# A change to a kernel

A Trainium2 kernel in Tile. Each change is traced through the code before it is run; then its result is given, and at the end why.

## The inputs

From the reference program:

~~~python
kernel_name = 'mk_conv_preact_d2_conv_nchw48_42d280'
~~~

The reference program's inputs, by name, type and shape:

~~~text
x: float32 [1, 48, 256, 256]
L0_conv_w_qkv: float32 [144, 48]
L0_conv_w_dw: float32 [144, 1, 3, 3]
L0_conv_temperature: float32 [8, 1, 1]
L0_conv_w_proj: float32 [48, 48]
L1_conv_Ws: float32 [3, 64, 64]
L1_conv_Hs: float32 [3, 64, 64]
L1_conv_Cs: float32 [3, 48, 48]
~~~

## The kernel

This version passes the check below. Parts that the changes do not touch are left out, as marked.

~~~python
from contextlib import ExitStack
import concourse.bass as bass
import concourse.tile as tile
from concourse import mybir
from concourse._compat import with_exitstack
from concourse.masks import make_identity
F32 = mybir.dt.float32
F32R = mybir.dt.float32r
AF = mybir.ActivationFunctionType
ALU = mybir.AluOpType
AX = mybir.AxisListType
PSUM = bass.MemoryType.PSUM
DRAM = bass.MemoryType.DRAM
C = 48
H = W = 256
HALF = H // 2
P2 = 2 * C
KS = 4
KK = KS * KS
NH = 8
HD = C * KK // NH
NT = (H // KS) * (W // KS)
NBORDER = (H // KS + 2) * (W // KS + 2) - NT
EPS = 1e-5
TMAX = 60.0
CH = 7
CR = 9
HC = 3 * C // NH
NP1 = CH * HC
PX = W // KS
# ... lines 31 to 33 left out
GROUPS = [(0, H0), (H0, NH)]
NOT = 3
TP = 256
T3 = 3
WS = 64
# ... lines 39 to 54 left out
):
    nc = tc.nc
    xc = x.rearrange("b c y x -> (b c) y x")
    oc = out.rearrange("b c y x -> (b c) y x")
    const = ctx.enter_context(tc.tile_pool(name="const", bufs=1))
    dram = ctx.enter_context(tc.tile_pool(name="dram", bufs=1, space=DRAM))
    TR = 2 * CR * KS + (CH - 1) * CR * KS
    CN = CR * PX
    t1 = [dram.tile([(h1 - h0) * HC, TR, W + 2], F32, name=f"t1_{h0}") for h0, h1 in GROUPS]
    qkv = [dram.tile([3, CH, HC * KK, CN + PX], F32, name=f"qkv{h}") for h in range(NH)]
    os_ = dram.tile([NT // TP, C * KK, TP], F32, name="os_")
    x1s = dram.tile([C, H, W], F32, name="x1s")
    ident = const.tile([128, 128], F32, name="ident")
    make_identity(nc, ident)
    ones = const.tile([C, 128], F32, name="ones")
    nc.vector.memset(ones, 1.0)
    gm = const.tile([P2, P2], F32, name="gm")
    nc.scalar.dma_start(out=gm, in_=gmat)
    wq = const.tile([P2, 2 * M0], F32, name="wq")
    nc.vector.memset(wq, 0.0)
    wr = const.tile([64 + C, M1], F32, name="wr")
    wp = const.tile([P2, P2], F32, name="wp")
    nc.vector.memset(wp, 0.0)
    for s in range(2):
        r = slice(s * C, (s + 1) * C)
        for h in range(NH if s == 0 else H0):
            o = s * M0 + h * HC if h < H0 else (h - H0) * HC
            nc.scalar.dma_start(
                out=(wq[r] if h < H0 else wr[0:C])[:, o : o + HC].rearrange("c (z e) -> c z e", z=3),
                in_=w_qkvT.rearrange("c (z h e) -> h c z e", z=3, h=NH)[h],
            )
        nc.scalar.dma_start(out=wp[r, r], in_=w_projT)
    dwt = const.tile([NP1, NH, 9], F32, name="dwt")
    dws = w_dw.rearrange("(z h e) i a b -> z e h (i a b)", z=3, h=NH)
    for z in range(3):
        for j in range(CH):
            p = j * HC + z * 6
            nc.sync.dma_start(out=dwt[p : p + 6], in_=dws[z])
    tb = const.tile([1, NH], F32, name="tb")
    nc.scalar.dma_start(out=tb, in_=temp.rearrange("h a b -> (a b) h"))
    tabs = const.tile([1, 2], F32, name="tabs")
    nc.vector.tensor_reduce(tabs[:, 0:1], tb, AX.X, ALU.max)
    nc.vector.tensor_reduce(tabs[:, 1:2], tb, AX.X, ALU.min, negate=True)
    tlarge = const.tile([1, 1], F32, name="tlarge")
    nc.vector.tensor_reduce(tlarge, tabs, AX.X, ALU.max)
    large = const.tile([1, 1], mybir.dt.int32, name="large")
    nc.vector.tensor_single_scalar(large, tlarge, TMAX, ALU.is_gt)
    nmx = const.tile([128, NH * NT // 128], F32, name="nmx")
    nc.vector.memset(nmx, 0.0)
    mean0 = const.tile([P2, 1], F32, name="mean0")
    rstd0 = const.tile([P2, 1], F32, name="rstd0")
    mean1 = const.tile([P2, 1], F32, name="mean1")
    rstd1 = const.tile([P2, 1], F32, name="rstd1")
    bias = const.tile([128, 2], F32, name="bias")
    same = const.tile([NP1, NP1], F32, name="same")
    nmul = const.tile([NP1, NH], F32, name="nmul")
    nadd = const.tile([NP1, 1], F32, name="nadd")
    def group_stats(st, mean, rstd, pool, pspool):
        mv = pool.tile([P2, 2], F32, name="mv")
        nc.vector.bn_aggr(mv, st.rearrange("p n s -> p (n s)"))
        pm = pspool.tile([P2, 1], F32, name="pm", tag="pstat")
        nc.tensor.matmul(pm, lhsT=gm, rhs=mv[:, 0:1], start=True, stop=True)
        nc.vector.tensor_copy(mean, pm)
        d = pool.tile([P2, 1], F32, name="gsd")
        nc.vector.tensor_sub(d, mv[:, 0:1], mean)
        e = pool.tile([P2, 1], F32, name="gse")
        nc.vector.scalar_tensor_tensor(e, d, d, mv[:, 1:2], ALU.mult, ALU.add)
        pv = pspool.tile([P2, 1], F32, name="pv", tag="pstat")
        nc.tensor.matmul(pv, lhsT=gm, rhs=e, start=True, stop=True)
        f = pool.tile([P2, 1], F32, name="gsf")
        nc.vector.tensor_scalar_add(f, pv, EPS)
        g = pool.tile([P2, 1], F32, name="gsg")
        nc.scalar.activation(g, f, AF.Sqrt)
        nc.vector.reciprocal(rstd, g)
        return mv, e
    def pointwise(ps, dst, xs, on_vector=False):
        nc.tensor.matmul(ps[: 2 * M0], lhsT=wq, rhs=xs.rearrange("p a b -> p (a b)"), start=True, stop=True)
        src = ps[: 2 * M0].rearrange("p (a b) -> p a b", a=2)
        dst = dst[:, :, 1 : W + 1]
        if on_vector:
            nc.vector.tensor_scalar_add(dst, src, bias[: 2 * M0, 0:1])
        else:
            nc.scalar.activation(dst, src, AF.Identity, bias=bias[: 2 * M0, 0:1])
    def both_halves(t, y, n, base=0):
        return [t[:, base + s * HALF + y : base + s * HALF + y + n, :] for s in range(2)]
    class Strip:
        def __init__(self, j):
            self.j = j
        def load(self):
            self.xs = cv.tile([64 + C, 2, W], F32, name="xs", bufs=3)
            for s, rows in enumerate(both_halves(xc, 2 * self.j, 2)):
                nc.sync.dma_start(out=self.xs[s * 64 : s * 64 + C], in_=rows)
        def run(self, ps):
            self.ot = ots[self.j % len(ots)]
            for s in range(2):
# ... lines 150 to 159 left out
        def store(self):
            for s, rows in enumerate(both_halves(t1[1], 2 * self.j, 2, base=1)):
                nc.sync.dma_start(out=rows, in_=self.ot[:, 2 * s : 2 * s + 2, :])
    class Depthwise:
        def __init__(self, h, r, pool=None):
            self.h, self.r = h, r
            self.pool, self.bufs = (pool, 4) if pool else (cv, 1)
        def load(self, engs=None):
            g = [i for i, (h0, h1) in enumerate(GROUPS) if h0 <= self.h < h1][0]
            c0 = (self.h - GROUPS[g][0]) * HC
            self.pad = self.pool.tile([NP1, KS + 2, W + 2], F32, name="pad", bufs=2 * self.bufs)
            rows = t1[g][c0 : c0 + HC, self.r * KS : self.r * KS + CH * CR * KS, :]
            rows = rows.rearrange("c (j y) x -> j c y x", j=CH)[:, :, : KS + 2, :]
            if engs:
                for j in range(CH):
                    engs[j % len(engs)].dma_start(out=self.pad[j * HC : (j + 1) * HC], in_=rows[j])
            else:
                nc.sync.dma_start(out=self.pad, in_=rows)
        def first(self):
            self.acc = self.pool.tile([NP1, KS, W], F32, name="acc", bufs=2)
            nc.scalar.mul(self.acc, self.pad[:, 0:KS, 0:W], dwt[:, self.h, 0:1])
        def taps_on_tensor(self, diag, ps):
            for i in range(2):
                for tap in range(9):
# ... lines 184 to 193 left out
        def tap(self, tap):
            dy, dx = divmod(tap, 3)
            nc.vector.scalar_tensor_tensor(
                self.acc,
                self.pad[:, dy : dy + KS, dx : dx + W],
                dwt[:, self.h, tap : tap + 1],
                self.acc,
                ALU.mult,
                ALU.add,
            )
        def square(self):
            self.sq = self.pool.tile([NP1, KS, W], F32, name="sq", tag="t4" if self.bufs == 1 else "sq", bufs=self.bufs)
            nc.scalar.activation(self.sq, self.acc, AF.Square)
        def reduce(self):
            self.ss = self.pool.tile([NP1, PX], F32, name="ss", bufs=self.bufs)
            nc.vector.tensor_reduce(self.ss, self.sq.rearrange("p a (x b) -> p x a b", b=KS), AX.XY, ALU.add)
        def norm(self):
            self.pn = one.tile([NP1, PX], F32, name="pn", tag="one")
            nc.tensor.matmul(self.pn, lhsT=same, rhs=self.ss, start=True, stop=True)
        def root(self, on_scalar=False):
            n = self.pool.tile([NP1, PX], F32, name="n", bufs=2)
            nc.vector.tensor_scalar_max(n, self.pn, 1e-24)
            y = self.pool.tile([NP1, PX], F32, name="y", bufs=2)
# ... lines 217 to 225 left out
            z = self.pool.tile([NP1, PX], F32, name="z", bufs=self.bufs)
# ... lines 227 to 232 left out
        def scale(self):
            self.o = self.pool.tile([NP1, KK, PX], F32, name="o", bufs=self.bufs)
            nc.vector.tensor_tensor(
                self.o.rearrange("p (a b) x -> p a b x", a=KS),
                self.acc.rearrange("p a (x b) -> p a b x", b=KS),
                self.y.rearrange("p (u v x) -> p u v x", u=1, v=1).to_broadcast([NP1, KS, KS, PX]),
                ALU.mult,
            )
        def high(self):
            self.oh = self.pool.tile([NP1, KK, PX], F32R, name="oh", bufs=self.bufs)
            nc.scalar.copy(self.oh, self.o)
        def low(self, eng=nc.vector):
            self.ol = self.pool.tile([NP1, KK, PX], F32R, name="ol", tag="t4", bufs=self.bufs)
            eng.tensor_sub(self.ol, self.o, self.oh.bitcast(F32))
        def store(self, parts=(0, 1, 2), eng=nc.gpsimd):
            px = slice(self.r * PX, (self.r + 1) * PX)
            for i in parts:
                eng.dma_start(
                    out=qkv[self.h][i].rearrange("j (c k) n -> (j c) k n", k=KK)[:, :, px],
                    in_=self.o if i == 2 else (self.ol if i else self.oh).bitcast(F32),
                )
    NB = NT // 128
    G = 2
    NM = NT // 512
    def load(to, src, n0, n1, eng=nc.sync):
        n = n0
        while n < n1:
            j = min(n // CN, CH - 1)
            m = min(n1, (j + 1) * CN if j < CH - 1 else NT)
            eng.dma_start(out=to[:, n - n0 : m - n0], in_=src[j, :, n - j * CN : m - j * CN])
            n = m
    def load_keys(kt, h, m, eng=nc.sync):
        col = m * 512, (m + 1) * 512
        k0, k1 = (qkv[h][i, :, HD : 2 * HD] for i in range(2))
        to = kt.bitcast(F32)
        load(to[0:HD, 0, :], k0, *col, eng)
        load(to[HD:128, 0, :], k1[:, 0:32], *col, eng)
        load(to[0:64, 1, :], k1[:, 32:], *col, eng)
        load(to[64:128, 1, :], k1[:, 32:], *col, eng)
    def load_queries(qt, h, g):
        col = g * 256, (g + 1) * 256
        to = qt.bitcast(F32)
        for i in range(2):
            qi = qkv[h][i, :, 0:HD]
            load(to[0:HD, i, :], qi, *col)
            load(to[HD:128, i, :], qi[:, 0:32], *col)
            load(to[i * 64 : (i + 1) * 64, 2, :], qi[:, 32:], *col)
    def logits(ps, qt, kts, q0, j):
        for i in range(2):
            for r in range(3):
                nc.tensor.matmul(
                    ps[:, i, :],
                    lhsT=qt[:, r, q0 : q0 + 128],
                    rhs=kts[2 * j + i][:, r // 2, :],
                    start=(r == 0),
                    stop=(r == 2),
                )
    def depthwise_all(h):
        rows = [Depthwise(h, r) for r in range(CR + 1)]
        rows[0].load()
        for i, d in enumerate(rows):
            if i < CR:
                rows[i + 1].load()
            d.first()
            for t in range(1, 9):
                d.tap(t)
            for f in (d.square, d.reduce, d.norm, d.root, d.scale, d.high, d.low, d.store):
                f()
    def depthwise_first():
        with tc.tile_pool(name="dg", bufs=1) as dg, tc.tile_pool(name="dps", bufs=3, space=PSUM) as dps:
            diag = dg.tile([NP1, 9, NP1], F32, name="diag")
# ... lines 304 to 307 left out
            def taps(r):
                if r in on_tensor:
                    rows[r].taps_on_tensor(diag, dps.tile([NP1, 2, 512], F32, name="dps"))
                else:
                    rows[r].first()
                    for t in range(1, 9):
                        rows[r].tap(t)
# ... lines 315 to 338 left out
    with tc.tile_pool(name="xn", bufs=1) as xnp, tc.tile_pool(name="cst", bufs=1) as cst, tc.tile_pool(
        name="nps", bufs=2, space=PSUM
    ) as nps, tc.tile_pool(name="pw", bufs=4, space=PSUM) as pw:
        zr = cst.tile([128, W + 2], F32, name="zr")
        nc.gpsimd.memset(zr, 0.0)
        for (h0, h1), t in zip(GROUPS, t1):
            for y in (0, H + 1):
                nc.gpsimd.dma_start(out=t[:, y, :], in_=zr[: (h1 - h0) * HC])
        xr = xnp.tile([P2, HALF, W], F32, name="xr")
        parts = [16] * 7 + [8, 4, 4]
        st0 = cst.tile([P2, HALF * W // 512, 6], F32, name="st0")
        for i, LR in enumerate(parts):
            j = sum(parts[:i])
            for s in range(2):
                eng = nc.sync if s == 0 else nc.scalar
                eng.dma_start(
                    out=xr[s * C : (s + 1) * C, j : j + LR, :], in_=xc[:, s * HALF + j : s * HALF + j + LR, :]
                )
            for i in range(0, LR, 2):
                nc.vector.bn_stats(st0[:, (j + i) // 2, :], xr[:, j + i : j + i + 2, :].rearrange("p a b -> p (a b)"))
        group_stats(st0, mean0, rstd0, cst, nps)
        nc.vector.tensor_scalar_mul(wq, wq, rstd0)
        nc.vector.tensor_scalar_mul(wr[0:C], wr[0:C], rstd0[0:C])
        nc.gpsimd.dma_start(out=wr[64 : 64 + C], in_=wr[0:C])
        for g, (w, k) in enumerate(((wq, P2), (wr, C))):
            m = w.shape[1]
            pb = nps.tile([128, 1], F32, name="pb0", tag="pstat")
            nc.tensor.matmul(pb[:m], lhsT=w[:k], rhs=mean0[:k], start=True, stop=True)
            nc.vector.tensor_scalar_mul(bias[:m, g : g + 1], pb[:m], -1.0)
        pick = cst.tile([2 * CH, NP1], F32, name="pick")
# ... lines 369 to 375 left out
        pk = nps.tile([NP1, NP1], F32, name="pk", bufs=1)
        nc.tensor.matmul(pk, lhsT=pick, rhs=pick, start=True, stop=True)
        nc.vector.tensor_copy(same, pk)
        row = cst.tile([1, NH + 1, NP1], F32, name="row")
        rv = row.rearrange("u i (j z c) -> u i j z c", j=CH, z=3)
# ... lines 381 to 387 left out
        pr = nps.tile([NP1, NH + 1], F32, name="pr", bufs=1)
        for i in range(NH + 1):
            nc.tensor.matmul(pr[:, i : i + 1], lhsT=row[:, i, :], rhs=ones[0:1, 0:1], start=True, stop=True)
        nc.vector.tensor_copy(nmul, pr[:, :NH])
        nc.vector.tensor_copy(nadd, pr[:, NH : NH + 1])
        OR = 8
        for y in range(0, HALF, OR):
            ot = xnp.tile([2 * M0, OR, W + 2], F32, name="ot0", bufs=4)
            nc.gpsimd.memset(ot[:, :, 0:1], 0.0)
            nc.gpsimd.memset(ot[:, :, W + 1 : W + 2], 0.0)
            for i in range(0, OR, 2):
                ps = pw.tile([128, 512], F32, name="pw")
                pointwise(ps, ot[:, i : i + 2, :], xr[:, y + i : y + i + 2, :], on_vector=(i // 2 % 2 == 1))
            for s, rows in enumerate(both_halves(t1[0], y, OR, base=1)):
                nc.sync.dma_start(out=rows, in_=ot[s * M0 : (s + 1) * M0])
    attention = ExitStack()
    cv = attention.enter_context(tc.tile_pool(name="cv", bufs=1))
    one = attention.enter_context(tc.tile_pool(name="one", bufs=2, space=PSUM))
    ots = [cv.tile([M1, 4, W + 2], F32, name=f"ot{i}") for i in range(NOT)]
    for t in ots:
        nc.gpsimd.memset(t[:, :, 0:1], 0.0)
        nc.gpsimd.memset(t[:, :, W + 1 : W + 2], 0.0)
    depthwise_first()
    with tc.If(nc.values_load(large) > 0):
        with tc.tile_pool(name="sps", bufs=2, space=PSUM) as sps:
            for j in range(HALF // 2):
                w = Strip(j)
                w.load()
                w.run(sps.tile([128, 2, 512], F32, name="sps"))
# ... lines 417 to 419 left out
        with tc.tile_pool(name="mk", bufs=NM) as mk, tc.tile_pool(name="mq", bufs=2) as mq, tc.tile_pool(
            name="mps", bufs=2, space=PSUM
        ) as mps:
            for h in range(NH):
                kts = []
                for m in range(NM):
                    kt = mk.tile([128, 2, 512], F32R, name="mkt")
                    load_keys(kt, h, m)
                    kts.append(kt)
                for nb in range(NB):
                    if nb % 2 == 0:
                        qt = mq.tile([128, 3, 256], F32R, name="mqt")
                        load_queries(qt, h, nb // 2)
                    mx = mq.tile([128, 4], F32, name="mx")
                    for j in range(4):
                        ps = mps.tile([128, 2, 512], F32, name="mps")
                        logits(ps, qt, kts, nb % 2 * 128, j)
                        cut = mq.tile([128, 1024], F32, name="cut")
# ... lines 438 to 442 left out
    with tc.tile_pool(name="ahead", bufs=2) as ah, tc.tile_pool(name="ae", bufs=3) as ae, tc.tile_pool(
        name="asm", bufs=6
    ) as asm, tc.tile_pool(name="ao", bufs=1) as ao, tc.tile_pool(name="big", bufs=3, space=PSUM) as big:
        MB = 8
        NK = NB // MB
        NG = NB // G
        keys, queries, values, oaccs = {}, {}, {}, {}
        def load_key(h, m, eng=nc.sync):
            keys[h, m] = ah.tile([128, 2, 512], F32R, name="kt", bufs=14)
            load_keys(keys[h, m], h, m, eng)
        def load_query(h, g):
            queries[h, g] = ah.tile([128, 3, 256], F32R, name="qt", bufs=2)
            load_queries(queries[h, g], h, g)
        def load_value(h, m):
            vt = ah.tile([HD, 4 * 128], F32, name="vt")
            load(vt, qkv[h][2, :, 2 * HD :], m * 512, (m + 1) * 512)
            values[h, m] = vt
        def turn(h, m):
            ps = one.tile([128, 4, HD], F32, name="pst", tag="one")
            for i in range(4):
                nc.tensor.transpose(ps[:, i, :], values[h, m][:, i * 128 : (i + 1) * 128], ident[:HD, :HD])
            vT = ah.tile([128, 4, HD], F32, name="vT", bufs=9)
            nc.scalar.copy(vT, ps)
            values[h, m] = vT
        e0 = ao.tile([128, NH * NB], F32, name="e0")
        nc.scalar.activation(e0, nmx, AF.Exp)
        def scores(h, nb):
            b = h * NB + nb
            e = ae.tile([128, NT], F32, name="e")
            zs = asm.tile([128, 4], F32, name="zs")
            kts = [keys[h, m] for m in range(NM)]
            for j in range(4):
                ps = big.tile([128, 2, 512], F32, name="big")
# ... lines 476 to 484 left out
        def normalised(h, nb, e, zs):
            b = h * NB + nb
            zt = asm.tile([128, 1], F32, name="zt")
            nc.vector.tensor_reduce(zt, zs, AX.X, ALU.add)
            zu = asm.tile([128, 1], F32, name="zu")
            nc.vector.scalar_tensor_tensor(zu, e0[:, b : b + 1], float(NBORDER), zt, ALU.mult, ALU.add)
            rz = asm.tile([128, 1], F32, name="rz")
            nc.vector.reciprocal(rz, zu)
            vn = asm.tile([128, HD], F32, name="vn")
            nc.vector.tensor_scalar_mul(vn, values[h, nb // 4][:, nb % 4, :], rz)
            return e, vn
        def weigh(h, g, blocks, k):
            ps = big.tile([128, 2, 512], F32, name="big")
# ... lines 498 to 508 left out
            if g == 0:
                oaccs[h, k] = ao.tile([128, 2, 4 * HD], F32, name="oacc", bufs=5)
                nc.vector.tensor_copy(oaccs[h, k], ps[:, :, : 4 * HD])
            else:
                nc.vector.tensor_add(oaccs[h, k], ps[:, :, : 4 * HD], oaccs[h, k])
        def store(h, m):
            pt = one.tile([HD, 4, 128], F32, name="pt", tag="one")
            for i in range(4):
                nc.tensor.transpose(pt[:, i, :], oaccs[h, m // 2][:, m % 2, i * HD : (i + 1) * HD], ident)
            oo = asm.tile([HD, 512], F32, name="oo", bufs=2)
            nc.scalar.copy(oo, pt.rearrange("p i n -> p (i n)"))
            for i in range(512 // TP):
                nc.gpsimd.dma_start(
                    out=os_[m * (512 // TP) + i, h * HD : (h + 1) * HD, :], in_=oo[:, i * TP : (i + 1) * TP]
                )
        load_query(0, 0)
        for m in range(NM):
            load_key(0, m, (nc.scalar, nc.sync, nc.gpsimd)[m % 3])
        for m in range(2):
            load_value(0, m)
            turn(0, m)
        strips = [[Strip(s)] if s < HALF // 2 else [] for s in range(NH * NG * NK + 2)]
        for s in range(2):
            for w in strips[s]:
                w.load()
        with tc.manual_schedule():
            load_query(0, 1)
            block = scores(0, 0)
            for h in range(NH):
                more = h + 1 < NH
                rows = {r: Depthwise(h + 1, r) for r in range(CR + 1)} if more else {}
                for g in range(NG):
                    p, d, n = rows.get(g - 2), rows.get(g - 1), rows.get(g)
                    if h == 0 and 0 < g <= 6:
                        load_value(0, g + 1)
                    if more and CR + 2 <= g < CR + 6:
                        for m in range(2):
                            load_value(h + 1, (g - CR - 2) * 2 + m)
                    if more and CR + 3 <= g < CR + 6:
                        for m in range(2):
                            load_key(h + 1, (g - CR - 3) * 2 + m)
                    blocks = [normalised(*block)]
                    block = scores(h, g * G + 1)
                    if more and g == NG - 1:
                        load_key(h + 1, 6)
                        load_key(h + 1, 7, nc.gpsimd)
                    if g + 2 < NG:
                        load_query(h, g + 2)
                    elif more:
# ... lines 558 to 580 left out
                    for k in range(NK):
# ... lines 582 to 588 left out
                        for w in strips[s]:
                            w.run(big.tile([128, 2, 512], F32, name="big"))
# ... lines 591 to 597 left out
                        if k == 2 and g + 1 in rows:
                            rows[g + 1].load()
                        if k == 3 and d:
                            d.scale()
                        if h == 0 and 0 < g <= 6 and k == 0:
                            turn(0, g + 1)
                        if more and CR + 2 <= g < CR + 6 and k in (0, 2):
                            turn(h + 1, (g - CR - 2) * 2 + k // 2)
                        if g == 0 and h > 0 and k == 0:
                            for m in range(6, 8):
                                store(h - 1, m)
                        if g == NG - 1 and k > 0:
                            for m in range(2 * k - 2, 2 * k):
                                store(h, m)
            for m in range(6, 8):
                store(NH - 1, m)
    attention.close()
    l1c = ctx.enter_context(tc.tile_pool(name="l1c", bufs=1))
    RP = TP // PX * KS
    NP = TP
    with tc.tile_pool(name="pj", bufs=3) as pj, tc.tile_pool(name="pjs", bufs=1) as pjs, tc.tile_pool(
        name="pps", bufs=3, space=PSUM
    ) as pps, tc.tile_pool(name="pp1", bufs=1, space=PSUM) as pp1:
        st1 = pjs.tile([P2, HALF * W // 512, 6], F32, name="st1")
        ov = os_.rearrange("t (c k) n -> t c k n", k=KK)
        for t in range(HALF // RP):
            ot = pj.tile([P2, KK, NP], F32, name="pot")
            xt = pj.tile([P2, RP, W], F32, name="pxt")
            for s in range(2):
                r = slice(s * C, (s + 1) * C)
                y0 = s * HALF + t * RP
                nc.sync.dma_start(out=ot[r], in_=ov[s * (NT // 2 // TP) + t])
                nc.sync.dma_start(out=xt[r], in_=xc[:, y0 : y0 + RP, :])
            xv = xt.rearrange("p (py ki) (px kj) -> p ki kj py px", ki=KS, kj=KS)
            for ki in range(KS):
                ps = pps.tile([P2, KS, NP], F32, name="pps")
                for i in range(0, KS, 2):
                    nc.tensor.matmul(
                        ps[:, i : i + 2, :],
                        lhsT=wp,
                        rhs=ot[:, ki * KS + i : ki * KS + i + 2, :],
                        start=True,
                        stop=True,
                    )
                nc.vector.tensor_add(
                    xv[:, ki], ps.rearrange("p k (py px) -> p k py px", py=RP // KS), xv[:, ki]
                )
            for i in range(0, RP, 2):
                nc.vector.bn_stats(
                    st1[:, (t * RP + i) // 2, :], xt[:, i : i + 2, :].rearrange("p a b -> p (a b)")
                )
            for s in range(2):
                y0 = s * HALF + t * RP
                nc.gpsimd.dma_start(out=x1s[:, y0 : y0 + RP, :], in_=xt[s * C : (s + 1) * C])
        gm2 = pjs.tile([P2, 64 + C], F32, name="gm2")
        nc.vector.memset(gm2, 0.0)
        for o in (0, 64):
            nc.vector.tensor_copy(gm2[:, o : o + C], gm[:, 0:C])
        mv1, e1 = group_stats(st1, mean1, rstd1, pjs, pp1)
        pc1 = pp1.tile([64 + C, 1], F32, name="pc1", tag="pstat")
        nc.tensor.matmul(pc1, lhsT=gm2, rhs=e1, start=True, stop=True)
        rstd2 = l1c.tile([64 + C, 1], F32, name="rstd2")
        nc.vector.tensor_scalar_add(rstd2, pc1, EPS)
        nc.scalar.activation(rstd2, rstd2, AF.Sqrt)
        nc.vector.reciprocal(rstd2, rstd2)
        csn = l1c.tile([64 + C, T3 * C], F32, name="csn")
        for s in range(2):
            nc.scalar.dma_start(
                out=csn[s * 64 : s * 64 + C].rearrange("c (t d) -> c t d", t=T3), in_=Cs.rearrange("t c d -> c t d")
            )
            r = slice(s * 64, s * 64 + C)
            nc.vector.tensor_scalar_mul(csn[r], csn[r], rstd2[r])
        mrow = pjs.tile([C, 128], F32, name="mrow")
        nc.vector.tensor_scalar_mul(mrow, ones, mean1[0:C])
        pb1 = pp1.tile([128, T3 * C], F32, name="pb1")
        nc.tensor.matmul(pb1, lhsT=mrow, rhs=csn[0:C], start=True, stop=True)
        cbias = l1c.tile([128, T3 * C], F32, name="cbias")
        nc.vector.tensor_copy(cbias, pb1)
    with tc.tile_pool(name="lx", bufs=3) as lx, tc.tile_pool(name="lz", bufs=2) as lz, tc.tile_pool(
        name="lr", bufs=2
    ) as lr, tc.tile_pool(name="ly", bufs=4) as ly, tc.tile_pool(name="ps1", bufs=2, space=PSUM) as ps1, tc.tile_pool(
        name="ps2", bufs=2, space=PSUM
    ) as ps2, tc.tile_pool(name="ps3", bufs=1, space=PSUM) as ps3:
        wsb = lz.tile([128, T3, 128], F32, name="wsb", bufs=1)
        nc.vector.memset(wsb, 0.0)
        hsb = lz.tile([128, T3, WS], F32, name="hsb", bufs=1)
        for s in range(2):
            r = slice(s * WS, (s + 1) * WS)
            nc.scalar.dma_start(out=wsb[r, :, r], in_=Ws.rearrange("t w v -> w t v"))
            nc.scalar.dma_start(out=hsb[r], in_=Hs.rearrange("t h g -> h t g"))
        HW = WS // 2
        units = [(yw, xh) for yw in range(H // WS) for xh in range(2)]
        NQ = 3
        xqs, rts, zts, blks, parts = {}, {}, {}, {}, {}
        def load_x(u):
            yw, xh = units[u]
            xcol = slice(xh * 128, (xh + 1) * 128)
            xq = lx.tile([64 + C, HW, 128], F32, name="lxq")
            for s in range(2):
                y0 = yw * WS + s * HW
                nc.sync.dma_start(out=xq[s * 64 : s * 64 + C], in_=x1s[:, y0 : y0 + HW, xcol])
            xqs[u] = xq
        def load_rows(u):
            yw, xh = units[u]
            xcol = slice(xh * 128, (xh + 1) * 128)
            rt = lr.tile([128, NQ * 8, 128], F32, name="lrt")
            for s in range(2):
                nc.sync.dma_start(
                    out=rt[s * WS : (s + 1) * WS],
                    in_=x1s[s * 24 : (s + 1) * 24, yw * WS : (yw + 1) * WS, xcol].rearrange("c y x -> y c x"),
                )
            rts[u] = rt
        def over_c(u):
            xq = xqs[u]
            zt = zts[u] = lz.tile([128, T3 * C, WS], F32, name="lzt")
            zv = zt.rearrange("p k (s y) -> p s y k", s=2)
            for y0 in range(0, HW, 3):
                n = min(3, HW - y0)
                pa = ps1.tile([128, 2, 512], F32, name="pa")
                for i in range(n):
                    for s in range(2):
                        r = slice(s * 64, s * 64 + C)
                        nc.tensor.matmul(
                            pa[:, s, i * T3 * C : (i + 1) * T3 * C],
                            lhsT=xq[r, y0 + i, :],
                            rhs=csn[r],
                            start=True,
                            stop=True,
                        )
                nc.vector.tensor_tensor(
                    zv[:, :, y0 : y0 + n, :],
                    pa[:, :, : n * T3 * C].rearrange("p s (y k) -> p s y k", y=n),
                    cbias.rearrange("p (u v k) -> p u v k", u=1, v=1).to_broadcast([128, 2, n, T3 * C]),
                    ALU.subtract,
                )
                yield
        def over_w(u, c0, c1):
            yt = ly.tile([128, T3, 512], F32, name="lyt")
            for t in range(T3):
                pb = ps2.tile([128, 4, 128], F32, name="pb2")
                for i in range(4):
                    for s, c in enumerate((c0, c1)):
                        nc.tensor.matmul(
                            pb[s * WS : (s + 1) * WS, i, :],
                            lhsT=zts[u][:, t * C + c + i, :],
                            rhs=wsb[:, t, :],
                            start=True,
                            stop=True,
                        )
                nc.scalar.copy(yt[:, t, :], pb.rearrange("p i x -> p (i x)"))
            return yt
        def over_h(u, q):
            pc = ps3.tile([128, 2, 512], F32, name="pc")
            for t in range(T3):
                for b in range(2):
                    for s in range(2):
                        r = slice(s * WS, (s + 1) * WS)
                        nc.tensor.matmul(
                            pc[b * WS : (b + 1) * WS, s, :],
                            lhsT=hsb[r, t, :],
                            rhs=parts[u, q][b][r, t, :],
                            start=(t == 0),
                            stop=(t == T3 - 1),
                        )
            residual(u, q, pc)
        def residual(u, q, pc):
            yw, xh = units[u]
            rv = rts[u][:, q * 8 : (q + 1) * 8, :].rearrange("p i x -> p (i x)")
            nc.vector.tensor_add(rv, pc.rearrange("p b n -> p (b n)"), rv)
            for s in range(2):
                c0 = s * 24 + q * 8
                nc.gpsimd.dma_start(
                    out=oc[c0 : c0 + 8, yw * WS : (yw + 1) * WS, xh * 128 : (xh + 1) * 128].rearrange("c y x -> y c x"),
                    in_=rts[u][s * WS : (s + 1) * WS, q * 8 : (q + 1) * 8, :],
                )
        with tc.manual_schedule():
            for u in range(2):
                load_x(u)
            for _ in over_c(0):
                pass
            late = None
            for u in range(len(units)):
                load_rows(u)
                if u + 2 < len(units):
                    load_x(u + 2)
                ahead = over_c(u + 1) if u + 1 < len(units) else iter(())
                for q in range(NQ):
                    parts[u, q] = []
                    for b in range(2):
                        c0 = b * 24 + q * 8
                        parts[u, q].append(over_w(u, c0, c0 + 4))
                        for _ in range(2):
                            next(ahead, None)
                    if late:
                        over_h(*late)
                    late = u, q
            over_h(*late)
def kernel(**inputs):
    import numpy as _np
    import concourse.bacc as _bacc
    from concourse.bass_utils import run_bass_kernel_spmd as _run
    chan = _np.arange(P2) % C
    half = _np.arange(P2) // C
    gmat = (chan[:, None] // 3 == chan[None, :] // 3).astype(_np.float32) / _np.float32(6)
    hmat = (
        (half[:, None] == half[None, :]) & (chan[:, None] // 6 == chan[None, :] // 6)
    ).astype(_np.float32)
    chead = (chan[:, None] // 6 == _np.arange(NH)[None, :]).astype(_np.float32)
    given = [
        ("x", _np.asarray(inputs["x"])),
        ("w_qkvT", _np.asarray(inputs["L0_conv_w_qkv"]).T),
        ("w_dw", _np.asarray(inputs["L0_conv_w_dw"])),
        ("temp", _np.asarray(inputs["L0_conv_temperature"])),
        ("w_projT", _np.asarray(inputs["L0_conv_w_proj"]).T),
        ("Ws", _np.asarray(inputs["L1_conv_Ws"])),
        ("Hs", _np.asarray(inputs["L1_conv_Hs"])),
        ("Cs", _np.asarray(inputs["L1_conv_Cs"])),
        ("gmat", gmat),
        ("hmat", hmat),
        ("chead", chead),
    ]
    nc = _bacc.Bacc("TRN2", target_bir_lowering=False, num_devices=1)
    arrays, args = {}, []
    for name, a in given:
        a = _np.ascontiguousarray(a)
        arrays[f"in_{name}_dram"] = a
        args.append(nc.dram_tensor(f"in_{name}_dram", a.shape, mybir.dt.from_np(a.dtype), kind="ExternalInput").ap())
    args.append(nc.dram_tensor("out_0_dram", (1, C, H, W), F32, kind="ExternalOutput").ap())
    with tile.TileContext(nc) as tc:
        conv_preact_kernel(tc, *args)
    r = _run(nc, [arrays], core_ids=[0])
    return r.results[0]["out_0_dram"]
~~~

## The check

Each version is built for the chip and then run in the instruction-level simulator with its race detector on. The run must end, and the outputs must be finite and agree with the reference within bounds. A version can fail by a data race, a semaphore race, a deadlock, NaN or inf, wrong values, a read of memory that it has not written, or a refusal by the build. The simulator fills memory that was never written with NaN and refuses most reads of bytes that still belong to an earlier tile. Tile gives a tile its slot at its first write; tiles of one tag take their slots in the order in which the code first writes them, while other ready work may be reordered; a deadlock over slots is found when the kernel is built.

## Change 1, to the kernel above

~~~diff
--- before.py
+++ after.py
@@ -73,7 +73,7 @@
     wq = const.tile([P2, 2 * M0], F32, name="wq")
     nc.vector.memset(wq, 0.0)
     wr = const.tile([64 + C, M1], F32, name="wr")
-    wp = const.tile([P2, P2], F32, name="wp")
+    wp = const.tile([64 + C, 64], F32, name="wp")
     nc.vector.memset(wp, 0.0)
     for s in range(2):
         r = slice(s * C, (s + 1) * C)
@@ -83,7 +83,7 @@
                 out=(wq[r] if h < H0 else wr[0:C])[:, o : o + HC].rearrange("c (z e) -> c z e", z=3),
                 in_=w_qkvT.rearrange("c (z h e) -> h c z e", z=3, h=NH)[h],
             )
-        nc.scalar.dma_start(out=wp[r, r], in_=w_projT)
+        nc.scalar.dma_start(out=wp[s * 64 : s * 64 + C, 0:C], in_=w_projT)
     dwt = const.tile([NP1, NH, 9], F32, name="dwt")
     dws = w_dw.rearrange("(z h e) i a b -> z e h (i a b)", z=3, h=NH)
     for z in range(3):
@@ -103,30 +103,29 @@
     nc.vector.memset(nmx, 0.0)
     mean0 = const.tile([P2, 1], F32, name="mean0")
     rstd0 = const.tile([P2, 1], F32, name="rstd0")
-    mean1 = const.tile([P2, 1], F32, name="mean1")
-    rstd1 = const.tile([P2, 1], F32, name="rstd1")
+    mean1 = const.tile([64 + C, 1], F32, name="mean1")
+    rstd1 = const.tile([64 + C, 1], F32, name="rstd1")
     bias = const.tile([128, 2], F32, name="bias")
     same = const.tile([NP1, NP1], F32, name="same")
     nmul = const.tile([NP1, NH], F32, name="nmul")
     nadd = const.tile([NP1, 1], F32, name="nadd")
-    def group_stats(st, mean, rstd, pool, pspool):
-        mv = pool.tile([P2, 2], F32, name="mv")
+    def group_stats(st, g, mean, rstd, pool, pspool):
+        n = g.shape[0]
+        mv = pool.tile([n, 2], F32, name="mv")
         nc.vector.bn_aggr(mv, st.rearrange("p n s -> p (n s)"))
-        pm = pspool.tile([P2, 1], F32, name="pm", tag="pstat")
-        nc.tensor.matmul(pm, lhsT=gm, rhs=mv[:, 0:1], start=True, stop=True)
+        pm = pspool.tile([n, 1], F32, name="pm", tag="pstat")
+        nc.tensor.matmul(pm, lhsT=g, rhs=mv[:, 0:1], start=True, stop=True)
         nc.vector.tensor_copy(mean, pm)
-        d = pool.tile([P2, 1], F32, name="gsd")
+        d = pool.tile([n, 1], F32, name="gsd")
         nc.vector.tensor_sub(d, mv[:, 0:1], mean)
-        e = pool.tile([P2, 1], F32, name="gse")
+        e = pool.tile([n, 1], F32, name="gse")
         nc.vector.scalar_tensor_tensor(e, d, d, mv[:, 1:2], ALU.mult, ALU.add)
-        pv = pspool.tile([P2, 1], F32, name="pv", tag="pstat")
-        nc.tensor.matmul(pv, lhsT=gm, rhs=e, start=True, stop=True)
-        f = pool.tile([P2, 1], F32, name="gsf")
+        pv = pspool.tile([n, 1], F32, name="pv", tag="pstat")
+        nc.tensor.matmul(pv, lhsT=g, rhs=e, start=True, stop=True)
+        f = pool.tile([n, 1], F32, name="gsf")
         nc.vector.tensor_scalar_add(f, pv, EPS)
-        g = pool.tile([P2, 1], F32, name="gsg")
-        nc.scalar.activation(g, f, AF.Sqrt)
-        nc.vector.reciprocal(rstd, g)
-        return mv, e
+        nc.scalar.activation(f, f, AF.Sqrt)
+        nc.vector.reciprocal(rstd, f)
     def pointwise(ps, dst, xs, on_vector=False):
         nc.tensor.matmul(ps[: 2 * M0], lhsT=wq, rhs=xs.rearrange("p a b -> p (a b)"), start=True, stop=True)
         src = ps[: 2 * M0].rearrange("p (a b) -> p a b", a=2)
@@ -356,7 +355,7 @@
                 )
             for i in range(0, LR, 2):
                 nc.vector.bn_stats(st0[:, (j + i) // 2, :], xr[:, j + i : j + i + 2, :].rearrange("p a b -> p (a b)"))
-        group_stats(st0, mean0, rstd0, cst, nps)
+        group_stats(st0, gm, mean0, rstd0, cst, nps)
         nc.vector.tensor_scalar_mul(wq, wq, rstd0)
         nc.vector.tensor_scalar_mul(wr[0:C], wr[0:C], rstd0[0:C])
         nc.gpsimd.dma_start(out=wr[64 : 64 + C], in_=wr[0:C])
@@ -401,7 +400,8 @@
             for s, rows in enumerate(both_halves(t1[0], y, OR, base=1)):
                 nc.sync.dma_start(out=rows, in_=ot[s * M0 : (s + 1) * M0])
     attention = ExitStack()
-    cv = attention.enter_context(tc.tile_pool(name="cv", bufs=1))
+    convolution = ExitStack()
+    cv = convolution.enter_context(tc.tile_pool(name="cv", bufs=1, side="right"))
     one = attention.enter_context(tc.tile_pool(name="one", bufs=2, space=PSUM))
     ots = [cv.tile([M1, 4, W + 2], F32, name=f"ot{i}") for i in range(NOT)]
     for t in ots:
@@ -521,6 +521,22 @@
                 nc.gpsimd.dma_start(
                     out=os_[m * (512 // TP) + i, h * HD : (h + 1) * HD, :], in_=oo[:, i * TP : (i + 1) * TP]
                 )
+        RP = TP // PX * KS
+        xts, pots = {}, {}
+        def image_rows(w, s, sub):
+            y = w * WS + s * 2 * RP + sub * RP
+            return slice(y, y + RP)
+        def load_input(xt, w, sub):
+            for s in range(2):
+                nc.sync.dma_start(
+                    out=xt[s * 64 : s * 64 + C, sub * RP : (sub + 1) * RP], in_=xc[:, image_rows(w, s, sub), :]
+                )
+        def load_output(ot, t):
+            for s in range(2):
+                nc.sync.dma_start(
+                    out=ot[s * 64 : s * 64 + C],
+                    in_=os_[t // 2 * 4 + s * 2 + t % 2].rearrange("(c k) n -> c k n", k=KK),
+                )
         load_query(0, 0)
         for m in range(NM):
             load_key(0, m, (nc.scalar, nc.sync, nc.gpsimd)[m % 3])
@@ -539,6 +555,15 @@
                 rows = {r: Depthwise(h + 1, r) for r in range(CR + 1)} if more else {}
                 for g in range(NG):
                     p, d, n = rows.get(g - 2), rows.get(g - 1), rows.get(g)
+                    if not more and g == 0:
+                        convolution.close()
+                        xw = ctx.enter_context(tc.tile_pool(name="xw", bufs=1, side="right"))
+                        early = ExitStack()
+                        pa = early.enter_context(tc.tile_pool(name="pa", bufs=1, side="right"))
+                        xts[0] = xw.tile([64 + C, 2 * RP, W], F32, name="xwt")
+                        nc.vector.memset(xts[0][32:64], 0.0)
+                        for sub in range(2):
+                            load_input(xts[0], 0, sub)
                     if h == 0 and 0 < g <= 6:
                         load_value(0, g + 1)
                     if more and CR + 2 <= g < CR + 6:
@@ -609,73 +634,84 @@
                         if g == NG - 1 and k > 0:
                             for m in range(2 * k - 2, 2 * k):
                                 store(h, m)
+                        if not more and g == NG - 1 and k == 1:
+                            pots[0] = pa.tile([64 + C, KK, TP], F32, name="pa")
+                            load_output(pots[0], 0)
             for m in range(6, 8):
                 store(NH - 1, m)
     attention.close()
     l1c = ctx.enter_context(tc.tile_pool(name="l1c", bufs=1))
-    RP = TP // PX * KS
-    NP = TP
+    xk = ctx.enter_context(tc.tile_pool(name="xk", bufs=2))
+    gm2 = l1c.tile([64 + C, 64 + C], F32, name="gm2")
+    nc.vector.memset(gm2, 0.0)
+    for i in (0, 64):
+        for j in (0, 64):
+            nc.scalar.dma_start(out=gm2[i : i + C, j : j + C], in_=gmat[0:C, 0:C])
     with tc.tile_pool(name="pj", bufs=3) as pj, tc.tile_pool(name="pjs", bufs=1) as pjs, tc.tile_pool(
         name="pps", bufs=3, space=PSUM
     ) as pps, tc.tile_pool(name="pp1", bufs=1, space=PSUM) as pp1:
-        st1 = pjs.tile([P2, HALF * W // 512, 6], F32, name="st1")
-        ov = os_.rearrange("t (c k) n -> t c k n", k=KK)
-        for t in range(HALF // RP):
-            ot = pj.tile([P2, KK, NP], F32, name="pot")
-            xt = pj.tile([P2, RP, W], F32, name="pxt")
+        st1 = pjs.tile([64 + C, HALF * W // 512, 6], F32, name="st1")
+        def store_x1(w, sub, eng):
             for s in range(2):
-                r = slice(s * C, (s + 1) * C)
-                y0 = s * HALF + t * RP
-                nc.sync.dma_start(out=ot[r], in_=ov[s * (NT // 2 // TP) + t])
-                nc.sync.dma_start(out=xt[r], in_=xc[:, y0 : y0 + RP, :])
-            xv = xt.rearrange("p (py ki) (px kj) -> p ki kj py px", ki=KS, kj=KS)
-            for ki in range(KS):
-                ps = pps.tile([P2, KS, NP], F32, name="pps")
-                for i in range(0, KS, 2):
-                    nc.tensor.matmul(
-                        ps[:, i : i + 2, :],
-                        lhsT=wp,
-                        rhs=ot[:, ki * KS + i : ki * KS + i + 2, :],
-                        start=True,
-                        stop=True,
+                eng.dma_start(
+                    out=x1s[:, image_rows(w, s, sub), :], in_=xts[w][s * 64 : s * 64 + C, sub * RP : (sub + 1) * RP]
+                )
+        NTP = HALF // RP
+        with tc.manual_schedule(engines={mybir.EngineType.SP}):
+            for t in range(NTP):
+                w, sub = divmod(t, 2)
+                if t:
+                    pots[t] = pj.tile([64 + C, KK, TP], F32, name="pot")
+                    load_output(pots[t], t)
+                if w:
+                    if sub == 0:
+                        xts[w] = (pjs if w == 1 else xk).tile([64 + C, 2 * RP, W], F32, name="xk")
+                        nc.gpsimd.memset(xts[w][32:64], 0.0)
+                    load_input(xts[w], w, sub)
+                xt = xts[w][:, sub * RP : (sub + 1) * RP]
+                xv = xt.rearrange("p (py ki) (px kj) -> p ki kj py px", ki=KS, kj=KS)
+                for ki in range(KS):
+                    ps = pps.tile([128, KS, TP], F32, name="pps")
+                    for i in range(0, KS, 2):
+                        for s in range(2):
+                            m = 64 if s == 0 else C
+                            nc.tensor.matmul(
+                                ps[s * 64 : s * 64 + m, i : i + 2, :],
+                                lhsT=wp[s * 64 : s * 64 + C, 0:m],
+                                rhs=pots[t][s * 64 : s * 64 + C, ki * KS + i : ki * KS + i + 2, :],
+                                start=True,
+                                stop=True,
+                            )
+                    nc.vector.tensor_add(
+                        xv[:, ki],
+                        ps[: 64 + C].rearrange("p k (py px) -> p k py px", py=RP // KS),
+                        xv[:, ki],
                     )
-                nc.vector.tensor_add(
-                    xv[:, ki], ps.rearrange("p k (py px) -> p k py px", py=RP // KS), xv[:, ki]
-                )
-            for i in range(0, RP, 2):
-                nc.vector.bn_stats(
-                    st1[:, (t * RP + i) // 2, :], xt[:, i : i + 2, :].rearrange("p a b -> p (a b)")
-                )
-            for s in range(2):
-                y0 = s * HALF + t * RP
-                nc.gpsimd.dma_start(out=x1s[:, y0 : y0 + RP, :], in_=xt[s * C : (s + 1) * C])
-        gm2 = pjs.tile([P2, 64 + C], F32, name="gm2")
-        nc.vector.memset(gm2, 0.0)
-        for o in (0, 64):
-            nc.vector.tensor_copy(gm2[:, o : o + C], gm[:, 0:C])
-        mv1, e1 = group_stats(st1, mean1, rstd1, pjs, pp1)
-        pc1 = pp1.tile([64 + C, 1], F32, name="pc1", tag="pstat")
-        nc.tensor.matmul(pc1, lhsT=gm2, rhs=e1, start=True, stop=True)
-        rstd2 = l1c.tile([64 + C, 1], F32, name="rstd2")
-        nc.vector.tensor_scalar_add(rstd2, pc1, EPS)
-        nc.scalar.activation(rstd2, rstd2, AF.Sqrt)
-        nc.vector.reciprocal(rstd2, rstd2)
+                for i in range(0, RP, 2):
+                    nc.vector.bn_stats(
+                        st1[:, (t * RP + i) // 2, :], xt[:, i : i + 2, :].rearrange("p a b -> p (a b)")
+                    )
+                if w == 1:
+                    store_x1(w, sub, nc.gpsimd)
+            for w in (0, 2, 3):
+                for sub in range(2):
+                    store_x1(w, sub, nc.sync)
+        group_stats(st1, gm2, mean1, rstd1, pjs, pp1)
         csn = l1c.tile([64 + C, T3 * C], F32, name="csn")
         for s in range(2):
             nc.scalar.dma_start(
                 out=csn[s * 64 : s * 64 + C].rearrange("c (t d) -> c t d", t=T3), in_=Cs.rearrange("t c d -> c t d")
             )
             r = slice(s * 64, s * 64 + C)
-            nc.vector.tensor_scalar_mul(csn[r], csn[r], rstd2[r])
+            nc.vector.tensor_scalar_mul(csn[r], csn[r], rstd1[r])
         mrow = pjs.tile([C, 128], F32, name="mrow")
         nc.vector.tensor_scalar_mul(mrow, ones, mean1[0:C])
         pb1 = pp1.tile([128, T3 * C], F32, name="pb1")
         nc.tensor.matmul(pb1, lhsT=mrow, rhs=csn[0:C], start=True, stop=True)
         cbias = l1c.tile([128, T3 * C], F32, name="cbias")
         nc.vector.tensor_copy(cbias, pb1)
-    with tc.tile_pool(name="lx", bufs=3) as lx, tc.tile_pool(name="lz", bufs=2) as lz, tc.tile_pool(
-        name="lr", bufs=2
-    ) as lr, tc.tile_pool(name="ly", bufs=4) as ly, tc.tile_pool(name="ps1", bufs=2, space=PSUM) as ps1, tc.tile_pool(
+    early.close()
+    with tc.tile_pool(name="lz", bufs=2) as lz, tc.tile_pool(name="lr", bufs=3) as lr, tc.tile_pool(name="ly", bufs=3) as ly, tc.tile_pool(name="ps1", bufs=2, space=PSUM) as ps1, tc.tile_pool(
         name="ps2", bufs=2, space=PSUM
     ) as ps2, tc.tile_pool(name="ps3", bufs=1, space=PSUM) as ps3:
         wsb = lz.tile([128, T3, 128], F32, name="wsb", bufs=1)
@@ -686,29 +722,22 @@
             nc.scalar.dma_start(out=wsb[r, :, r], in_=Ws.rearrange("t w v -> w t v"))
             nc.scalar.dma_start(out=hsb[r], in_=Hs.rearrange("t h g -> h t g"))
         HW = WS // 2
-        units = [(yw, xh) for yw in range(H // WS) for xh in range(2)]
+        units = [(yw, xh) for yw in (0, 2, 3, 1) for xh in range(2)]
         NQ = 3
-        xqs, rts, zts, blks, parts = {}, {}, {}, {}, {}
-        def load_x(u):
+        rts, zts, parts = {}, {}, {}
+        def load_rows(u, q):
+            yw, xh = units[u]
+            rt = rts[u, q] = lr.tile([128, 8, 128], F32, name="lrt")
+            for s in range(2):
+                c0 = s * 24 + q * 8
+                nc.sync.dma_start(
+                    out=rt[s * WS : (s + 1) * WS],
+                    in_=x1s[c0 : c0 + 8, yw * WS : (yw + 1) * WS, xh * 128 : (xh + 1) * 128].rearrange("c y x -> y c x"),
+                )
+        def over_c(u):
             yw, xh = units[u]
             xcol = slice(xh * 128, (xh + 1) * 128)
-            xq = lx.tile([64 + C, HW, 128], F32, name="lxq")
-            for s in range(2):
-                y0 = yw * WS + s * HW
-                nc.sync.dma_start(out=xq[s * 64 : s * 64 + C], in_=x1s[:, y0 : y0 + HW, xcol])
-            xqs[u] = xq
-        def load_rows(u):
-            yw, xh = units[u]
-            xcol = slice(xh * 128, (xh + 1) * 128)
-            rt = lr.tile([128, NQ * 8, 128], F32, name="lrt")
-            for s in range(2):
-                nc.sync.dma_start(
-                    out=rt[s * WS : (s + 1) * WS],
-                    in_=x1s[s * 24 : (s + 1) * 24, yw * WS : (yw + 1) * WS, xcol].rearrange("c y x -> y c x"),
-                )
-            rts[u] = rt
-        def over_c(u):
-            xq = xqs[u]
+            xq = xts[yw]
             zt = zts[u] = lz.tile([128, T3 * C, WS], F32, name="lzt")
             zv = zt.rearrange("p k (s y) -> p s y k", s=2)
             for y0 in range(0, HW, 3):
@@ -719,7 +748,7 @@
                         r = slice(s * 64, s * 64 + C)
                         nc.tensor.matmul(
                             pa[:, s, i * T3 * C : (i + 1) * T3 * C],
-                            lhsT=xq[r, y0 + i, :],
+                            lhsT=xq[r, y0 + i, xcol],
                             rhs=csn[r],
                             start=True,
                             stop=True,
@@ -762,34 +791,36 @@
             residual(u, q, pc)
         def residual(u, q, pc):
             yw, xh = units[u]
-            rv = rts[u][:, q * 8 : (q + 1) * 8, :].rearrange("p i x -> p (i x)")
+            rv = rts[u, q].rearrange("p i x -> p (i x)")
             nc.vector.tensor_add(rv, pc.rearrange("p b n -> p (b n)"), rv)
             for s in range(2):
                 c0 = s * 24 + q * 8
                 nc.gpsimd.dma_start(
                     out=oc[c0 : c0 + 8, yw * WS : (yw + 1) * WS, xh * 128 : (xh + 1) * 128].rearrange("c y x -> y c x"),
-                    in_=rts[u][s * WS : (s + 1) * WS, q * 8 : (q + 1) * 8, :],
+                    in_=rts[u, q][s * WS : (s + 1) * WS],
                 )
         with tc.manual_schedule():
-            for u in range(2):
-                load_x(u)
             for _ in over_c(0):
                 pass
             late = None
             for u in range(len(units)):
-                load_rows(u)
-                if u + 2 < len(units):
-                    load_x(u + 2)
+                if u == 1:
+                    xts[1] = xw.tile([64 + C, HW, W], F32, name="xwt")
+                    for s in range(2):
+                        nc.sync.dma_start(
+                            out=xts[1][s * 64 : s * 64 + C], in_=x1s[:, WS + s * HW : WS + (s + 1) * HW, :]
+                        )
                 ahead = over_c(u + 1) if u + 1 < len(units) else iter(())
                 for q in range(NQ):
+                    load_rows(u, q)
                     parts[u, q] = []
                     for b in range(2):
                         c0 = b * 24 + q * 8
                         parts[u, q].append(over_w(u, c0, c0 + 4))
                         for _ in range(2):
                             next(ahead, None)
-                    if late:
-                        over_h(*late)
+                        if b == 0 and late:
+                            over_h(*late)
                     late = u, q
             over_h(*late)
 def kernel(**inputs):
~~~

### Trace

1. Hunks in order.
- `wp` becomes [112, 64]; `w_projT` goes to rows `s*64:s*64+48`, columns 0:48.
- `mean1`, `rstd1` become [112, 1]; `group_stats` takes the group matrix `g`, and Sqrt runs in place on `f`.
- `cv` moves to its own stack `convolution`, `side="right"`.
- New helpers `image_rows`, `load_input`, `load_output`.
- At h=7, g=0: `cv` closes, pools `xw` and `pa` open, and `xts[0]` is set and loaded.
- At h=7, g=15, k=1: `pots[0]` is loaded from `os_`.
- Projection loop: pool `xk` (2 slots), `gm2` [112,112], two matmul row groups into one `pps` tile, `store_x1`, SP in manual order.
- Last stage: `lx` removed, `lr` bufs=3 with per-q tiles, `ly` bufs 4 to 3, `over_c` reads `xts[yw]`, `xts[1]` reloaded, `over_h` moved to `b == 0`.

2. Constants. NT=4096, TP=256, PX=64, RP=16, NB=32, NG=16, NK=4, NM=8, NTP=8. `os_` has 16 tiles, and tile i covers image rows 16i to 16i+16.

3. Indices. `load_output(t)` reads tile `t//2*4 + s*2 + t%2`. `image_rows` starts at `w*64 + s*32 + sub*16`.
- t=0: tiles 0, 2; rows 0, 32.
- t=3: tiles 5, 7; rows 80, 112.
- t=7: tiles 13, 15; rows 208, 240.
Each tile number times 16 gives the row, so the two agree. `xts[w][s*64+c, y]` is row `w*64+s*32+y`, which is the old `xq` layout with HW=32.

4. Is `pots[0]` loaded before head 7 is stored? It needs tiles 0 and 2, written by `store(h, 0)` and `store(h, 1)` (tiles 2m, 2m+1). At g=15, k=1, `range(0, 2)` stores m=0,1 just above the new lines. Heads 0 to 6 stored those tiles in their own last g. The read follows the writes in traced order on the pool tile `os_`.

5. Closing `cv` at h=7, g=0. `rows` is `{}` when `more` is false. Strips exist for s<64, which is h=0 only (NG*NK=64). The printed lines show no later `cv` use. Lines 558 to 597 are left out.

6. Partitions 48:64.
- `xts[0]`, `xts[1]`, `xts[2]`, `xts[3]` get `memset([32:64])` before the loads overwrite 32:48.
- `ps` for s=0 has m=64, and columns 48:64 of `wp` are zero from the memset, so `ps[48:64]` is written as 0.
- `tensor_add` over 112 partitions then reads written data, and `bn_stats` gives finite zeros there.
- Rows and columns 48:64 of `gm2` are zero, so variance is 0 and `rstd1` is 1/sqrt(EPS), which is finite.
- `pots` rows 48:64 are never read; the same holds for the reloaded `xts[1]`, read only through `r`.
- Groups: 3 channels times 2 halves at 1/6, and each partition sees equal pixel counts, so the statistics hold.

7. PSUM in the projection. `ps` is [128, 4, 256] fp32, 4 KiB, two banks; `i:i+2` is 512 columns, one bank. For one i, s=0 reads partitions 0:48 and writes `ps[0:64]`; s=1 reads 64:112 and writes `ps[64:112]`, in the same bank. Are these two row tiles in one bank? They are. The Trainium skill, page "PSUM — Partial Sum Buffer", quotes the vendor that different row tiles may not access one bank at once, while its measured error is for one bank and one quadrant. Here s=0 writes quadrants 0,1 and s=1 writes quadrants 2,3. Each `start=True` clears bits only in its own quadrants, and nothing accumulates. In `over_c` and `over_h` the row groups go to separate banks via index `s`. This is a new pattern that no semaphore orders, so it remains a possible bank conflict. Bank count: `pps` 3×2, `pstat` 1, `pb1` 1, total 8.

8. Slots in the projection. `xts[1]` comes from `pjs`; `xts[2]` and `xts[3]` take the two slots of `xk`. `pot` rotates through 3 slots, freed by matmuls. The SP stores for w=0,2,3 are traced after all loads, so no load waits behind them. No cycle.

9. Reload of `xts[1]`. Tag `xwt` in `xw` has one slot, held by `xts[0]`. Its readers are the stores, `over_c(0)` and `over_c(1)`. `over_c(1)` yields 11 times (y0=0,3,…,30), and u=0 calls `next` 12 times, so it is fully traced before u=1. The reload at u=1 on SP waits only for earlier work. It is first read in `over_c(6)` at u=5. Its source rows 64:128 were stored by `store_x1(1, sub, nc.gpsimd)`.

10. `lr`, 3 slots. `load_rows(u,q)` takes the slot of the tile three steps back. That tile's `residual` was traced two steps back, in the step after its own. The wait points backwards only.

11. `ly`, 3 slots. Does `over_w` ever need a fourth live tile?
- Step (0,0): b=0 writes A0, b=1 writes A1; `late` is None. Two live.
- Step (0,1): b=0 writes B0 into slot 3; `over_h(0,0)` is traced and reads A0, A1; b=1 writes B1 into A0's slot.
- B1's first ScalarE copy waits on the `over_h` matmuls, which stand before B1's matmuls in the PE order.
- Those matmuls need `pc` (`ps3`, one buffer), which from `over_h(0,1)` on is freed by the earlier `residual` add on VectorE.
- Step (0,2): C0 takes A1's slot, already read. `over_h(0,1)` reads `parts[0,1]`, both present. C1 takes B0's slot.
- The final `over_h(*late)` covers (7,2).
At most three tiles are live, so the move to `b == 0` matches bufs=3.

12. SBUF, per partition.
- Projection: `xw` 32 KiB, `pa` 16, `xk` 64, `pj` 48, `pjs` 32 plus `st1` 1.5 and `mrow` 0.5, total 194 KiB.
- Added to that are `l1c` (448+576+576 = 1600 B) and `const`: `ident` 512, `ones` 512, `gm` 384, `wp` 256, `dwt` 288, `nmx` 1024, `same` 504, small tiles, and `wq`, `wr` at a few hundred bytes each (M0, M1 are left out). That is about 5 KiB.
- The total is near 201 KiB against about 208.
- Last stage: `xw` 32, `xk` 64, `lzt` 2×36=72, `wsb`+`hsb` 2.25, `lr` 12, `ly` 18 gives 200.25 KiB = 205056 B. Adding 1600 B and about 4.5 to 5.5 KB of `const` gives about 211.5 to 212.3 KB against about 212,800 B. It fits narrowly; the exact sum needs M0 and M1.
- At h=7, `xw`+`pa` (48 KiB) replace `cv`. The printed `cv` tiles (`ot` 12, `pad` 12, `acc` 8, `t4`, `o`, `oh` 12, `xs` 6) come to about 50 KiB.

13. Pool order. On the right side: `cv` closes, `xw` and `pa` open, `early.close()` pops `pa`, and `xw` closes last through `ctx`. That is last-in first-out per side. The name `pa` in `over_c` is a local. In-place Sqrt on `f` and the 32-partition memsets at start partition 32 are ordinary SBUF operands. `csn[r]` and `rstd1[r]` start on the same partition.

14. Weighing. No fault is certain. The possible ones, in the order met, are a space refusal in the last stage, where the margin is under 2 KB, and a bank conflict between the two row groups writing one `pps` bank. The second is the riskiest new access. The line `ps[s * 64 : s * 64 + m, i : i + 2, :]` keeps the two writes in disjoint quadrants, which the measured rule treats as separate. The forecast is a pass, with a real chance of a PSUM conflict or a build refusal.

Verdict before the run: it passes the check (chance of passing: 60 in 100).

### Result

The version passed the check. It also gave the right result on a Trainium2 chip.

## Why change 1 passed

A near version read memory that it had not written, or went out of bounds:

~~~text
RuntimeError: Attempt to read data for psum tensor pps_50544 (id: 3043) accessed memory that's potentially conflicting with
  - pt_50492 (line 517, id: 3041)
  - pt_50501 (line 517, id: 3042)
~~~

From that version to this one (the hunks that bear on the fault; 4 others are left out):

~~~diff
--- before.py
+++ after.py
@@ -74,5 +74,6 @@
     nc.vector.memset(wq, 0.0)
     wr = const.tile([64 + C, M1], F32, name="wr")
-    wp = const.tile([64 + C, C], F32, name="wp")
+    wp = const.tile([64 + C, 64], F32, name="wp")
+    nc.vector.memset(wp, 0.0)
     for s in range(2):
         r = slice(s * C, (s + 1) * C)
@@ -83,5 +84,5 @@
                 in_=w_qkvT.rearrange("c (z h e) -> h c z e", z=3, h=NH)[h],
             )
-        nc.scalar.dma_start(out=wp[s * 64 : s * 64 + C], in_=w_projT)
+        nc.scalar.dma_start(out=wp[s * 64 : s * 64 + C, 0:C], in_=w_projT)
     dwt = const.tile([NP1, NH, 9], F32, name="dwt")
     dws = w_dw.rearrange("(z h e) i a b -> z e h (i a b)", z=3, h=NH)
@@ -564,4 +562,5 @@
                         pa = early.enter_context(tc.tile_pool(name="pa", bufs=1, side="right"))
                         xts[0] = xw.tile([64 + C, 2 * RP, W], F32, name="xwt")
+                        nc.vector.memset(xts[0][32:64], 0.0)
                         for sub in range(2):
                             load_input(xts[0], 0, sub)
@@ -668,4 +667,5 @@
                     if sub == 0:
                         xts[w] = (pjs if w == 1 else xk).tile([64 + C, 2 * RP, W], F32, name="xk")
+                        nc.gpsimd.memset(xts[w][32:64], 0.0)
                     load_input(xts[w], w, sub)
                 xt = xts[w][:, sub * RP : (sub + 1) * RP]
@@ -675,7 +675,8 @@
                     for i in range(0, KS, 2):
                         for s in range(2):
+                            m = 64 if s == 0 else C
                             nc.tensor.matmul(
-                                ps[s * 64 : s * 64 + C, i : i + 2, :],
-                                lhsT=wp[s * 64 : s * 64 + C],
+                                ps[s * 64 : s * 64 + m, i : i + 2, :],
+                                lhsT=wp[s * 64 : s * 64 + C, 0:m],
                                 rhs=pots[t][s * 64 : s * 64 + C, ki * KS + i : ki * KS + i + 2, :],
                                 start=True,
~~~

The weak point is the gap at partitions 48 to 63. The change puts the halves at 0:48 and 64:112, yet `tensor_add` reads `ps[: 64 + C]`, all 112 partitions. The deciding rule comes from the check and the message: the simulator refuses most reads of bytes that still belong to an earlier tile.

The near version wrote only `ps[s * 64 : s * 64 + C, i : i + 2, :]`, so 16 of the 112 partitions that the add reads were never written. The message names `pps_50544` against `pt_50492` and `pt_50501`, transpose tiles of `store` with HD = 96 partitions, which cover the gap. It names no instruction; the one printed reader of a `pps` tile is that `tensor_add`.

Here `m = 64 if s == 0 else C` with `lhsT=wp[s * 64 : s * 64 + C, 0:m]` writes partitions 0:64. `wp` is 64 columns wide, zeroed by `nc.vector.memset(wp, 0.0)` and loaded only in `0:C`, so the gap receives zeros. In the kernel before the change, the [96, 96] `wp` wrote every partition that the add read.

The `memset` lines on `xts[0][32:64]` and `xts[w][32:64]` close the same gap in SBUF; their removal alone was not run.

The trace in hindsight. The forecast was right. Step 6 decided it: it found `ps[48:64]` written as zero and the `xts` gap set. Step 14 ranked other risks above that one.

Step 12 says "about 211.5 to 212.3 KB"; its own terms give 205056 + 1600 + 4500 to 5500 = 211156 to 212156 B.

Step 5 rested on left-out lines for the strip index; step 12 estimated `wq` and `wr`. Step 5 says that lines 558 to 597 are left out, but lines 581, 589 and 590 of that range are printed. Step 9 leaves out two readers of `xts[0]`, the `tensor_add` and the `bn_stats` of the projection loop; both stand before the reload, so its conclusion holds.

The build settles the space doubt. The passing version keeps step 7's two row tiles in one bank. The checker reported no conflict and the chip result was right, but the Trainium skill, page "PSUM — Partial Sum Buffer", quotes a vendor rule against concurrent row tiles in a bank, so timing safety stays unshown.

To carry over. When a change moves two 48-partition halves to starts 0 and 64, list each instruction that spans 0:112 and find the line that writes partitions 48:64 of every operand under its own tile name, in PSUM as well as SBUF.
